# A change to a kernel

A Trainium2 kernel in raw Bass. Each change is traced through the code before it is run; then its result is given, and at the end why.

## The inputs

The reference program's inputs, by name, type and shape:

~~~text
L0_attn_x: float32 [4, 2048, 256]
L0_attn_qkv_w: float32 [768, 256]
L0_attn_qkv_b: float32 [768]
L0_attn_proj_w: float32 [256, 256]
L0_attn_proj_b: float32 [256]
L0_attn_projection_matrix: float32 [64, 16]
L0_ffn_ln_gamma: float32 [256]
L0_ffn_ln_beta: float32 [256]
L0_ffn_mu: float32 [256, 16, 16]
L0_ffn_scale: float32 [1]
L0_ffn_w1: float32 [16, 256, 64]
L0_ffn_b1: float32 [16, 64]
L0_ffn_w2: float32 [16, 64, 256]
L0_ffn_b2: float32 [16, 256]
L1_attn_Wq: float32 [256, 256]
L1_attn_Wk: float32 [256, 256]
L1_attn_Wv: float32 [256, 256]
L1_attn_Wo: float32 [256, 256]
L1_ffn_router_w: float32 [32, 256]
L1_ffn_expert_weights: float32 [32, 256, 256]
~~~

## The kernel

This version passes the check below. Parts that the changes do not touch are left out, as marked.

~~~python
import concourse.bass as bass
from concourse import mybir
from contextlib import ExitStack
import numpy as np
fp32 = mybir.dt.float32
bf16 = mybir.dt.bfloat16
ALU = mybir.AluOpType
ACT = mybir.ActivationFunctionType
AX = mybir.AxisListType.X
ds = bass.ds
B, N, D = 4, 2048, 256
P = 128
TPB = N // P
NT = B * TPB
H, HD = 16, 16
M = 64
DC = D // P
VW = 32
G = H // 4
E0, S0, HID = 16, 16, 64
NS = E0 * S0
E1 = 32
LN_EPS = 1e-5
FEAT_EPS = 1e-6
MASKED = -1e30
class Memory:
    def __init__(self, nc, ctx, stage):
        self.nc, self.ctx, self.stage, self.sems = nc, ctx, stage, []
    def sb(self, name, shape, dt=fp32):
        return self.ctx.enter_context(self.nc.sbuf_tensor(f"{self.stage}_{name}", shape, dt))
    def ps(self, name, shape, dt=fp32):
        return self.ctx.enter_context(self.nc.psum_tensor(f"{self.stage}_{name}", shape, dt))
    def sem(self, name):
        self.sems.append(self.ctx.enter_context(self.nc.semaphore(f"{self.stage}_{name}")))
        return self.sems[-1]
    def clear(self):
        with self.nc.Block() as block:
            @block.gpsimd
# ... lines 39 to 44 stand in the diff
    back(0, 0)
    with eng.Fori(1, TPB // 4) as q:
        front(q * 2, 0)
        back(q * 2 - 1, 1)
        front(q * 2 + 1, 1)
        back(q * 2, 0)
    back(TPB // 2 - 1, 1)
def newton_rstd(nc, dve, mean, rstd, st, scratch, ve_ready, root_ready, before, rounds=1):
    v = nc.vector
    t1, t2, ve, var = (scratch[n][:, 0:mean.shape[1]] for n in ("t1", "t2", "ve", "var"))
    v.tensor_tensor(mean, st[:, :, 1], st[:, :, 4], ALU.add)
    v.tensor_tensor(t1, st[:, :, 1], st[:, :, 4], ALU.subtract)
    v.tensor_tensor(var, st[:, :, 2], st[:, :, 5], ALU.add)
    dve.drain()
    v.tensor_scalar(mean, mean, 0.5, None, ALU.mult)
    v.tensor_tensor(t1, t1, t1, ALU.mult)
    v.tensor_scalar(var, var, 1.0 / D, None, ALU.mult)
    dve.drain()
    v.tensor_scalar(t1, t1, 0.25, None, ALU.mult)
    dve.drain()
# ... lines 65 to 93 left out
def linear_attention(nc, mem, io, keep, st):
    X, mean, rstd, ident = keep["X"], keep["mean"], keep["rstd"], keep["ident"]
# ... lines 96 to 150 left out
    def bank_user(unit, more):
        n = ring.index(unit) - 4
        while n >= 0 and ring[n][0] == "A" and not more:
            n -= 4
        return ring[n] if n >= 0 else None
    with ExitStack() as sub:
        m = Memory(nc, sub, "la")
        (z_ready, k_unit, k_by_act, k_by_dve, w_done, sub_done, exp_done, kf_ready, ft_used, kv_saved, kv_turned, kv_built,
         q_unit, q_by_act, q_by_dve, xb_done, seen) = (m.sem(n) for n in (
             "z_ready", "k_unit", "k_by_act", "k_by_dve", "w_done", "sub_done", "exp_done", "kf_ready", "ft_used", "kv_saved",
             "kv_turned", "kv_built", "q_unit", "q_by_act", "q_by_dve", "xb_done", "seen"))
        x_in, ve_ready, root_ready, zeroed, rc_ready, widened = (m.sem(n) for n in ("x_in", "ve_ready", "root_ready", "zeroed", "rc_ready", "widened"))
        pW = [m.ps(f"pW{i}", [P, 2, DC, 4 * M]) for i in range(2)]
        R = [m.ps(f"R{i}", [P, 512]) for i in range(4)]
        pKV = R[3][:, 0:G * M]
# ... lines 166 to 171 left out
        def _(sp):
# ... lines 173 to 189 left out
        def _(dve):
# ... lines 191 to 200 left out
            def functions(b):
# ... lines 202 to 208 left out
                def values(qd):
                    for w in range(2):
                        n = 8 * qd + 6 + w
                        dve.wait_ge(k_unit, b * KU + n + 1)
                        v.tensor_tensor(vx[qd % 2][:, 2 * w:2 * w + 2, :, 0:HD], R[k_bank(n)][:, :].rearrange("p (a h e) -> p a h e", a=2, h=H),
                                        vb[:, :].rearrange("p (h e) -> p h e", h=H).unsqueeze(1).broadcast_to([P, 2, H, HD]),
                                        ALU.add).then_inc(k_by_dve, 1)
                def centre(s):
                    dve.wait_ge(w_done, b * (2 * TPB) + s + 1)
                    src = pW[s % 2][:, :, :, :].rearrange("p r c (i m) -> p (r c i) m", m=M)
# ... lines 219 to 227 left out
                def build_kv():
                    dve.wait_ge(kv_turned, b + 1)
                    dve.wait_ge(made, NU_DE)
                    for g in range(2):
                        rows = slice(g * M, (g + 1) * M)
                        src = R[3][rows, 0:2 * P].rearrange("p (c e) -> p c e", e=VW)
# ... lines 234 to 237 left out
                def empty(unit):
# ... lines 239 to 252 left out
                    src = R[ring.index(unit) % 4]
# ... lines 254 to 273 left out
            def body(b, more):
                normalise, values, centre, build_kv, empty = functions(b)
                next_normalise, next_values = functions(b + 1)[:2]
                for s in range(LAST_SLOT + 1):
# ... lines 278 to 288 left out
                    for unit in q_slot.get(s, []):
                        if unit[0] not in ("Ea", "Eb", "A"):
                            empty(unit)
                    if more and s < TPB:
# ... lines 293 to 299 left out
                    if more and s == 2 * TPB - 1:
# ... lines 301 to 304 left out
                    if not more and s == 2 * TPB - 1:
                        done = slice(0, (B - 1) * TPB)
                        newton_rstd(nc, dve, mean[:, done], rstd[:, done], st[:, done, :], ln, ve_ready, root_ready, B, 2)
                    if more and s == 2 * TPB + 2:
                        next_normalise(1, range(4))
                if more:
# ... lines 311 to 313 left out
        def _(act):
# ... lines 315 to 331 left out
            sc.activation(ty, R[3][:, 0:NS], ACT.Copy).then_inc(mu_copied, 1)
# ... lines 333 to 338 left out
            def functions(b):
                def empty_k(n):
                    qd, kind, c = n // 8, n % 8 // 2, n % 2
                    act.wait_ge(k_unit, b * KU + n + 1)
                    if kind == 0:
                        last = sc.activation(zT[:, c, :], R[k_bank(n)][:, :], ACT.Copy)
                    elif kind == 1:
                        last = sc.activation(kT[qd % 2][:, c, :], R[k_bank(n)][:, :], ACT.Identity, bias=kb[:, c:c + 1])
                    else:
                        last = sc.activation(qT[:, qd, c, :], R[k_bank(n)][:, :], ACT.Identity, bias=qb[:, c:c + 1])
                    last.then_inc(k_by_act, 1)
                def empty_q(unit):
# ... lines 351 to 353 left out
                    if kind in ("Ea", "Eb"):
                        c = 0 if kind == "Ea" else 4
                        sc.activation(FT[x // 4 % 2][:, c:c + 4, x % 4 * P:(x % 4 + 1) * P], R[ring.index(unit) % 4][:, :].rearrange("p (c t) -> p c t", c=4),
                                      ACT.Copy, scale=0.125, bias=FEAT_EPS).then_inc(q_by_act, 1)
                    else:
                        act.wait_ge(rc_ready, b * (TPB // 4) + x)
                        sc.activation(dn[:, :], R[ring.index(unit) % 4][:, :], ACT.Copy, bias=FEAT_EPS).then_inc(q_by_act, 1)
# ... lines 361 to 373 left out
            def body(b, more):
                empty_k, empty_q, widen = functions(b)
                next_empty_k = functions(b + 1)[0]
                for s in range(LAST_SLOT + 1):
# ... lines 378 to 381 left out
                    if ("N", (s - TPB - 7) // 4, 0) in q_slot.get(s, []):
                        widen((s - TPB - 7) // 4)
                    for unit in q_slot.get(s, []):
# ... lines 385 to 391 left out
                    if s == TPB + 1:
                        act.wait_ge(ft_used, b * TPB + TPB)
                        sc.activation(kvs[:, :], pKV, ACT.Copy).then_inc(kv_saved, 1)
                    for unit in q_slot.get(s, []):
                        if unit[0] == "D":
                            empty_q(unit)
                        if unit[0] == "A" and more and unit[1] < 6:
                            next_empty_k(unit[1])
                    if more and s == 2 * TPB - 1:
                        act.wait_ge(ve_ready, b + 2)
                        sc.activation(ln["t2"][:, 0:TPB], ln["ve"][:, 0:TPB], ACT.Sqrt).then_inc(root_ready, 1)
                    if not more and s == 2 * TPB - 1:
# ... lines 404 to 408 left out
        def _(pool):
            g = nc.gpsimd
            ident, identb = keep["ident"], keep["identb"]
            g.memset(FM[:, :], 0.0).then_inc(made, 1)
            g.memset(ones[:, :], 1.0).then_inc(made, 1)
            g.memset(ident[:, :], 0.0).then_inc(made, 1)
            pool.wait_ge(made, IDENT - 1)
            g.affine_select(out=ident[:, :], in_=ident[:, :], compare_op=ALU.not_equal, fill=1.0,
                            base=0, pattern=[[-1, P]], channel_multiplier=1).then_inc(made, 1)
            pool.wait_ge(made, IDENT)
            g.tensor_copy(identb[:, :], ident[:, :]).then_inc(made, 1)
# ... lines 420 to 443 left out
                    pool.sem_inc(seen, 1)
                    nc.gpsimd.tensor_scalar(ft[s % 4][:, :], ft[s % 4][:, :], 0.125, FEAT_EPS, ALU.mult, ALU.add).then_inc(kf_ready, 1)
                    pool.wait_ge(z_ready, b * TPB + s + 1)
                    pool.sem_inc(seen, 1)
                    nc.gpsimd.tensor_tensor(X[:, ds(b * TPB + s, 1), :], X[:, ds(b * TPB + s, 1), :], pb[:, :].unsqueeze(1), ALU.add).then_inc(xb_done, 1)
        @block.tensor
        def _(pe):
            mm = nc.tensor.matmul
            def functions(b):
                def k_emptied(n):
                    if n % 8 < 6:
                        pe.wait_ge(k_by_act, b * KA + n // 8 * 6 + n % 8 + 1)
                    else:
                        pe.wait_ge(k_by_dve, b * KD + n // 8 * 2 + n % 8 - 5)
                def q_emptied_wait(unit):
                    by_act, count = q_emptied(unit)
                    pe.wait_ge(*((q_by_act, b * QA + count + 1) if by_act else (q_by_dve, b * QD + count + 1)))
                def make_k(n):
                    qd, kind, c = n // 8, n % 8 // 2, n % 2
                    out = R[k_bank(n)]
# ... lines 464 to 469 stand in the diff
                    elif kind < 3:
                        if b == 0 and n == 2:
                            pe.wait_ge(w_sem, WEIGHTS)
                        col = (0, D, 0)[kind] + c * P
                        pe.wait_ge(k_by_act, b * KA + 6 * qd + 2)
                        for a in range(DC):
                            last = mm(out[:, :], W[:, a, col:col + P], zT[:, a, :], start=(a == 0), stop=(a == DC - 1))
                    else:
                        for w in range(2):
                            f = 2 * c + w
                            for a in range(DC):
                                last = mm(out[:, w * D:(w + 1) * D], zT[:, a, f * P:(f + 1) * P], W[:, a, 2 * D:3 * D],
                                          start=(a == 0), stop=(a == DC - 1))
                    last.then_inc(k_unit, 1)
                def exponents(s):
                    qd, f = s % TPB // 4, s % 4
                    pe.wait_ge(k_by_act, b * KA + 6 * qd + (4 if s < TPB else 6))
                    pe.wait_ge(sub_done, b * (2 * TPB) + s + 1)
                    src = kT[qd % 2] if s < TPB else qT[:, qd]
                    for c in range(DC):
                        for r in range(2):
                            rows = slice(64 * r, 64 * r + 64)
                            last = mm(pW[s % 2][:, r, c, :], src[rows, c, f * P:(f + 1) * P], FM[rows, :], start=True, stop=True)
# ... lines 493 to 495 left out
                    pe.wait_ge(kf_ready, b * TPB + s + 1)
                    pe.wait_ge(k_by_dve, b * KD + 2 * qd + 2)
                    for blk in range(2):
                        for g in range(2):
                            for j in range(4):
                                h = 8 * blk + 2 * j + g
                                last = mm(pKV[32 * j:32 * j + 32, (2 * blk + g) * M:(2 * blk + g + 1) * M],
                                          vx[qd % 2][:, f, h, :], ft[s % 4][:, feature_column(h):feature_column(h) + M],
                                          start=False, stop=True, skip_group_check=True)
                    last.then_inc(ft_used, 1)
                def make_q(unit, more):
                    kind, x, h = unit
                    n = ring.index(unit)
                    out = R[n % 4]
                    user = bank_user(unit, more)
                    if user is not None and user[0] == "A":
                        functions(b + 1)[1](user[1])
                    elif user is not None:
                        q_emptied_wait(user)
                    elif n == 3:
# ... lines 516 to 521 stand in the diff
                            last = nc.tensor.transpose(out[:, c * P:(c + 1) * P], ft[x % 4][:, feature_column(2 * k):feature_column(2 * k) + P], ident[:, :])
                        last.then_inc(q_unit, 1)
                    elif kind in ("D", "N"):
                        q_emptied_wait(("Eb", 4 * x + 3, 0))
                        for c in range(8) if kind == "D" else range(4 * h, 4 * h + 4):
                            j = c % 4
                            last = mm(out[32 * j:32 * j + 32, :], (NU if kind == "N" else DE)[:, c, :], FT[x % 2][:, c, :],
# ... lines 529 to 534 stand in the diff
                            for c in range(DC):
                                last = mm(out[:, w * D:(w + 1) * D], oT[x % 2][:, c, f * P:(f + 1) * P], PW[:, c, :],
                                          start=(c == 0), stop=(c == DC - 1))
                        last.then_inc(q_unit, 1)
                return make_k, k_emptied, exponents, add_kv, q_emptied_wait, make_q
            def first(b):
                pe.wait_ge(made, IDENT)
                pe.wait_ge(mu_squared, 1)
                for c in range(DC):
                    last = mm(R[3][:, 0:NS], ones[:, :], sq[:, c, :], start=(c == 0), stop=(c == DC - 1))
                last.then_inc(mu_summed, 1)
                make_k, k_emptied = functions(b)[:2]
                for n in range(8):
                    users = [o for o in range(n) if k_bank(o) == k_bank(n)]
                    if users:
                        k_emptied(users[-1])
                    make_k(n)
            def body(b, more):
                make_k, k_emptied, exponents, add_kv, q_emptied_wait, make_q = functions(b)
                next_make_k, next_k_emptied = functions(b + 1)[:2]
                pe.wait_ge(q_by_act, b * QA + 1)
                pe.wait_ge(q_by_dve, b * QD + 1)
                k_emptied(5)
                k_emptied(7)
                if b == 0:
                    pe.wait_ge(made, ZEROS)
                    pe.wait_ge(mu_copied, 1)
                    pe.wait_ge(fm_sem, 8 * 16)
                mm(pKV, zeros[:, 0:P], zeros[:, :], start=True, stop=True)
                for s in range(LAST_SLOT + 1):
                    if s < 2 * TPB:
                        exponents(s)
                    nxt = (s // 4 + 1) * 8 + s % 4 * 2
                    if nxt < KU:
                        make_k(nxt)
                        make_k(nxt + 1)
# ... lines 571 to 579 stand in the diff
                    for unit in q_slot.get(s, []):
                        if unit[0] != "A":
                            make_q(unit, more)
                        elif more:
                            user = bank_user(unit, True)
                            (next_k_emptied(user[1]) if user[0] == "A" else q_emptied_wait(user))
                            next_make_k(unit[1])
            batches(pe, first, body)
    m.sems.extend(mem.sems)
    m.clear()
def soft_mixture(nc, mem, io, keep, st):
    X, mean, rstd, ident = keep["X"], keep["mean"], keep["rstd"], keep["ident"]
    mu, ones, gam, bet, scol = keep["mu"], keep["ones"], keep["gam"], keep["bet"], keep["scol"]
    QT, PB = TPB // 4, TPB // 2
    NP = E0 // 2
    w1, w2 = mem.sb("w1", [P, DC, E0, HID]), mem.sb("w2", [P, NP, D])
    b1, b2 = mem.sb("b1", [P, NP]), mem.sb("b2", [P, 2, D])
    ln = {n: mem.sb(f"ln_{n}", [P, NT]) for n in ("t1", "t2", "ve", "var")}
    RING = 5 * TPB // 2
    XN = mem.sb("XN", [P, RING, D + 2])
# ... lines 600 to 608 left out
    Hs, Hp = mem.sb("Hs", [P, NP, S0]), mem.sb("Hp", [P, NP, 2 * S0])
# ... lines 610 to 624 left out
    PARTS = [(b, p, n) for b in range(B) for n in [2 if b == 0 else 4] for p in range(PB // n)]
    def at(b, t):
        return (b * TPB + t) % RING
    def part_of(b, i):
        return next(k for k, (pb, p, n) in enumerate(PARTS) if pb == b and i // n == p)
    EARLY = PB + PB // 2
    XN_AT = {}
    for w, (lo, hi) in enumerate(((EARLY, 3 * PB), (3 * PB, 4 * PB))):
        for g in range(lo, hi):
            XN_AT.setdefault((w, (g - lo) * 6 // (hi - lo)), []).append(g)
    PARTS_AT = {(0, 2): [part_of(1, 4)], (0, 5): [part_of(2, 0), part_of(2, 4)], (1, 5): [part_of(3, 0), part_of(3, 4)]}
    with ExitStack() as sub:
        m = Memory(nc, sub, "sm")
        (loads, ve_ready, root_ready, xn_ready, squared, ss_ready, ss_root, rn_ready, t_done, t_out, p_done, l_out, cm_ready, cm_turned,
         dg_ready, mr_ready, sub_done, ed_ready, ed_used, si_ready, si_turned, siT_ready, h_done, hs_ready, hp_ready, so_done, so_ready,
         c_ready, x_ready, nrm_ready) = (m.sem(n) for n in (
             "loads", "ve_ready", "root_ready", "xn_ready", "squared", "ss_ready", "ss_root", "rn_ready", "t_done", "t_out", "p_done",
             "l_out", "cm_ready", "cm_turned", "dg_ready", "mr_ready", "sub_done", "ed_ready", "ed_used", "si_ready", "si_turned",
             "siT_ready", "h_done", "hs_ready", "hp_ready", "so_done", "so_ready", "c_ready", "x_ready", "nrm_ready"))
        pT = [m.ps(f"pT{u}", [P, DC, 2 * P]) for u in range(2)]
# ... lines 645 to 651 stand in the diff
        def _(sp):
            for dst, src in ((w1[:, 0, :, :], io["w1"][:, 0:P, :].rearrange("e p h -> p e h")),
                             (w1[:, 1, :, :], io["w1"][:, P:D, :].rearrange("e p h -> p e h")),
                             (w2[0:HID, :, :], io["w2"].rearrange("(k a) h d -> a h k d", a=2)[0]),
                             (w2[HID:P, :, :], io["w2"].rearrange("(k a) h d -> a h k d", a=2)[1]),
                             (b1[0:HID, :], io["b1"].rearrange("(k a) h -> a h k", a=2)[0]),
                             (b1[HID:P, :], io["b1"].rearrange("(k a) h -> a h k", a=2)[1])):
                with nc.allow_non_contiguous_dma(reason="a bias as columns, once"):
                    sp.dma_start(dst, src).then_inc(loads, 16)
            for e in range(E0):
                rows = slice(e % 8 * S0, (e % 8 + 1) * S0)
                sp.dma_start(b2[rows, e // 8, :], io["b2"][e].partition_broadcast(S0)).then_inc(loads, 16)
            sp.wait_ge(loads, LOADED)
            for c in range(3):
                sp.dma_start(keep["W"][:, :, c * D:(c + 1) * D],
                             io[("WqT", "WkT", "WvT")[c]].rearrange("(c p) n -> p c n", p=P)).then_inc(loads, 16)
            for dst, src in ((keep["cos"], io["cos"]), (keep["sin"], io["sin"])):
                sp.dma_start(dst[:, :, :], src.rearrange("(t p) j -> p t j", p=P)).then_inc(loads, 16)
            sp.wait_ge(loads, LOADS)
        @block.vector
        def _(dve):
# ... lines 673 to 717 left out
            def add(b, i):
# ... lines 719 to 722 left out
                for u in range(2):
                    last = v.scalar_tensor_tensor(X[:, t + u:t + u + 1, :], pL[UNITS.index(("C", b, i)) % 2][:, u:u + 1, :], rr[:, t + u:t + u + 1],
                                                  X[:, t + u:t + u + 1, :], ALU.mult, ALU.add)
                last.then_inc(x_ready, 1)
# ... lines 727 to 747 left out
            for b in range(B):
                def between(k):
                    if b == 0 and k < QT:
                        row_maxima_of(0, k)
                    for g in XN_AT.get((b, k), []):
                        normalise(g)
                    for part in PARTS_AT.get((b, k), []):
# ... lines 755 to 761 left out
                v.tensor_reduce(ccol[:, :], pM[:, 0, :].rearrange("p (h q) -> p h q", h=2), AX, ALU.max)
                dve.drain()
                for h in range(2):
                    last = v.tensor_scalar(dg[:, h, :], ident[:, :], ccol[:, h:h + 1], None, ALU.mult)
# ... lines 766 to 768 left out
                v.tensor_copy(mrow[:, :], pM[:, 1, :])
# ... lines 770 to 790 left out
                v.tensor_tensor(Hs[:, :, :], pH[:, :, :], b1[:, :].unsqueeze(2).broadcast_to([P, NP, S0]), ALU.add).then_inc(hs_ready, 1)
# ... lines 792 to 807 left out
        def _(act):
# ... lines 809 to 825 left out
            def turned(n):
# ... lines 827 to 829 left out
                sc.activation(xT[n % 3][:, :, :], pT[n % 2][:, :, :], ACT.Copy).then_inc(t_out, 1)
            def scale_logits(n):
# ... lines 832 to 836 left out
                for u in range(2):
                    t = b * TPB + 2 * i + u
                    last = sc.activation(L[b % 2][:, 2 * i + u, :], pL[n % 2][:, u, :], ACT.Copy, scale=rn[:, t:t + 1])
# ... lines 840 to 873 left out
            for b in range(B):
                def between(k):
                    if b + 1 < B and k < AHEAD:
                        unit(UNITS.index(("A", b + 1, k)))
                    for g in XN_AT.get((b, k), []):
                        square(g)
                    if k != 5:
                        for part in PARTS_AT.get((b, k), []):
# ... lines 882 to 900 left out
                sc.activation(siT[:, :, :], pM[:, :, :], ACT.Copy).then_inc(siT_ready, 1)
                between(4)
                act.wait_ge(hs_ready, b + 1)
                for a in range(2):
                    rows = slice(a * HID, (a + 1) * HID)
                    last = sc.activation(Hp[rows, :, a * S0:(a + 1) * S0], Hs[rows, :, :], ACT.Gelu)
                last.then_inc(hp_ready, 1)
                between(5)
                for part in PARTS_AT.get((b, 5), []):
                    take_root(part)
                if b + 1 == B:
                    turned(UNITS.index(LAST_C))
                for kind, ub, i in rest(b):
                    unit(UNITS.index((kind, ub, i)))
                    if kind == "C" and i + 3 < PB:
                        weights(b, i + 3)
        @block.tensor
        def _(pe):
            mm = nc.tensor.matmul
            def turn(n):
                kind, b, i = UNITS[n]
                if n >= 2:
                    pe.wait_ge(t_out, n - 1)
                pe.wait_ge(xn_ready if kind == "A" else c_ready, b * PB + i + 1)
                for u in range(2):
                    for c in range(DC):
                        src = XN[:, at(b, 2 * i + u), c * P:(c + 1) * P] if kind == "A" else C[(b * PB + i) % 3][:, u, c * P:(c + 1) * P]
                        last = nc.tensor.transpose(pT[n % 2][:, c, u * P:(u + 1) * P], src, ident[:, :])
                last.then_inc(t_done, 1)
            def product(n):
                kind, b, i = UNITS[n]
# ... lines 932 to 939 stand in the diff
                        last = mm(pL[n % 2][:, u, :], xT[n % 3][:, c, u * P:(u + 1) * P], (mu if kind == "A" else SO)[:, c, :],
                                  start=(c == 0), stop=(c == DC - 1))
                last.then_inc(p_done, 1)
            def unit(n):
# ... lines 944 to 949 stand in the diff
            for b in range(B):
                def between(k):
# ... lines 952 to 957 stand in the diff
                            t = 4 * q + j
# ... lines 959 to 969 stand in the diff
                last.then_inc(mr_ready, 1)
                between(1)
                collect(0)
                collect(1)
                between(2)
                collect(2)
                collect(3)
                between(3)
                pe.wait_ge(si_ready, b + 1)
                for h in range(2):
                    for c in range(DC):
                        last = nc.tensor.transpose(pM[:, c, h * P:(h + 1) * P], si[:, h, c * P:(c + 1) * P], ident[:, :])
                last.then_inc(si_turned, 1)
                between(4)
                pe.wait_ge(loads, LOADED)
                pe.wait_ge(siT_ready, b + 1)
                for e in range(E0):
                    k, a = e // 2, e % 2
                    for c in range(DC):
                        last = mm(pH[a * HID:(a + 1) * HID, k, :], w1[:, c, e, :], siT[:, c, e * S0:(e + 1) * S0],
# ... lines 990 to 995 stand in the diff
                    last = mm(pA[h][32 * j:32 * j + 32, 0:D], Hp[:, k, :], w2[:, k, :], start=True, stop=True)
                last.then_inc(so_done, 1)
                if b + 1 == B:
                    turn(UNITS.index(LAST_C))
                for u in rest(b):
                    unit(UNITS.index(u))
    m.clear()
ROOM = 55.0 / HD ** -0.5
LOOSE = 124.0 / HD ** -0.5
def project_qkv(nc, mem, io, keep, nn, st):
    X, mean, rstd, ident = keep["X"], keep["mean"], keep["rstd"], keep["ident"]
    W, cos, sin = keep["W"], keep["cos"], keep["sin"]
    ln = {n: mem.sb(f"ln_{n}", [P, TPB]) for n in ("t1", "t2", "ve", "var")}
    z = [mem.sb(f"z{f}", [P, D]) for f in range(4)]
    zT = [mem.sb(f"zT{f}", [P, DC, P]) for f in range(4)]
    xc = [mem.sb(f"xc{u}", [P, 2 * D]) for u in range(2)]
    xs = [mem.sb(f"xs{u}", [P, 2 * D]) for u in range(2)]
    rqk = [mem.sb(f"rqk{f}", [P, G, 2, 4 * HD]) for f in range(4)]
    rv = [mem.sb(f"rv{f}", [P, H // 2, 3 * HD]) for f in range(4)]
# ... lines 1015 to 1023 left out
    pT = [mem.ps(f"pT{u}", [P, DC, P]) for u in range(2)]
    pQK = [mem.ps(f"pQK{u}", [P, 2 * D]) for u in range(2)]
    pV = [mem.ps(f"pV{u}", [P, D]) for u in range(2)]
    pR = [mem.ps(f"pR{u}", [P, G, P]) for u in range(2)]
# ... lines 1028 to 1030 left out
    BH = B * H
# ... lines 1032 to 1037 left out
    pK, pM, pG = pT[0][0:BH, 0, :], pT[1][:, 0, 0:BH], pV[0][0:1, 0:P]
# ... lines 1039 to 1044 left out
    with nc.Block() as block:
        @block.sync
        def _(sp):
# ... lines 1048 to 1089 left out
        def _(dve):
# ... lines 1091 to 1138 left out
            v.tensor_scalar(dg[:, :], ident[0:BH, 0:BH], kcol[:, 0:1], None, ALU.mult).then_inc(dg_ready, 1)
            dve.wait_ge(spread, 1)
            for b in range(B):
                last = v.tensor_tensor(bd[:, b * TPB:(b + 1) * TPB, :], q2[:, b * TPB:(b + 1) * TPB, :],
                                       pM[:, b * H:(b + 1) * H].unsqueeze(1).broadcast_to([P, TPB, H]), ALU.mult)
# ... lines 1144 to 1162 left out
        def _(pool):
# ... lines 1164 to 1201 left out
        def _(act):
# ... lines 1203 to 1205 left out
            def turn(q, f):
                act.wait_ge(turned, q * 4 + f + 5)
                nc.scalar.activation(zT[f][:, :, :], pT[f % 2][:, :, :], ACT.Copy).then_inc(zT_ready, 1)
            def value(q, f):
                act.wait_ge(v_done, q * 4 + f + 1)
                act.wait_ge(v_stored[f], q * 16 + 16)
                nc.scalar.activation(rv[f][:, :, :].rearrange("p x (a e) -> p x a e", a=3)[:, :, 0::2, :],
                                     pV[f % 2][:, :].rearrange("p (x a e) -> p x a e", a=2, e=HD), ACT.Copy).then_inc(v_ready, 1)
# ... lines 1214 to 1248 left out
        def _(pe):
# ... lines 1250 to 1252 left out
            def turn(q, f):
                pe.wait_ge(z_ready, q * 4 + f + 1)
                pe.wait_ge(zT_ready, q * 4 + f + 1)
                for c in range(DC):
                    last = nc.tensor.transpose(pT[f % 2][:, c, :], z[f][:, c * P:(c + 1) * P], ident[:, :])
                last.then_inc(turned, 1)
            def project(q, f):
                pe.wait_ge(zT_ready, q * 4 + f + 3)
                pe.wait_ge(rot_ready, q * 4 + f + 1)
                for c in range(DC):
                    last = mm(pQK[f % 2][:, :], zT[f][:, c, :], W[:, c, 0:2 * D], start=(c == 0), stop=(c == DC - 1))
                last.then_inc(qk_done, 1)
                pe.wait_ge(v_ready, q * 4 + f + 1)
                for c in range(DC):
                    last = mm(pV[f % 2][:, :], zT[f][:, c, :], W[:, c, 2 * D:3 * D], start=(c == 0), stop=(c == DC - 1))
                last.then_inc(v_done, 1)
            def turn_qk(q, f):
                pe.wait_ge(rec_ready, q * 4 + f + 3)
                pe.wait_ge(qkT_ready, q * 4 + f + 1)
                for g in range(G):
                    last = nc.tensor.transpose(pR[f % 2][:, g, :], rqk[f][:, g, :, :].rearrange("p q e -> p (q e)"), ident[:, :])
                last.then_inc(rqk_turned, 1)
            def quad(q, before):
                for f in range(4):
                    turn(q, f)
                    if f:
                        project(q, f - 1)
# ... lines 1280 to 1285 stand in the diff
            for f in range(4):
# ... lines 1287 to 1298 stand in the diff
KS = KR + 3
VC = 6 * HD
VCOL = (0, HD, 3 * HD, 4 * HD)
def split_terms(v, dve, parts, src):
    v.tensor_copy(parts[:, 0, :], src)
    dve.drain()
    v.tensor_tensor(src, src, parts[:, 0, :], ALU.subtract)
    dve.drain()
    v.tensor_copy(parts[:, 1, :], src)
    dve.drain()
    return v.tensor_tensor(parts[:, 2, :], src, parts[:, 1, :], ALU.subtract)
def load_terms(sp, keep, n, QT, KT, cols, done, which=range(12)):
    src = keep["terms"]
    for k in which:
        x, slot = k % 2, k // 2
        dst, terms = ((QT, TERMS_Q), (KT, TERMS_K))[x]
        rows = src[ds(n, 1), terms[slot], x * 64:(x + 1) * 64, cols].rearrange("i (h e) n -> (i e) h n", h=4)
        sp.dma_start(dst[slot * HD:(slot + 1) * HD, :, cols], rows).then_inc(done, 16)
def row_maxima(nc, mem, io, keep):
    nmax, identb, need_max = keep["nmax"], keep["identb"], keep["need_max"]
# ... lines 1319 to 1325 left out
    pS = [mem.ps(f"pS{s}", [P, 1024]) for s in range(3)]
# ... lines 1327 to 1329 left out
    with nc.Block() as block:
        @block.gpsimd
        def _(pool):
# ... lines 1333 to 1337 left out
        def _(sp):
# ... lines 1339 to 1352 left out
        def _(dve):
            need = dve.value_load(need_max[0:1, 0:1], min_val=0, max_val=1)
            with dve.If(need > 0):
# ... lines 1356 to 1359 left out
                with dve.Fori(0, B * G) as n:
# ... lines 1361 to 1364 left out
                    for i, (t, h, k) in enumerate(units):
                        width = min(1024, (t + 1) * P - k * 1024)
                        dve.wait_ge(scored, n * U + i + 1)
                        v.tensor_reduce(pm[:, t, h, k:k + 1], pS[i % 3][:, 0:width], AX, ALU.max).then_inc(reduced, 1)
# ... lines 1369 to 1373 left out
        def _(pe):
            need = pe.value_load(need_max[0:1, 0:1], min_val=0, max_val=1)
            with pe.If(need > 0):
                pe.wait_ge(made, 2)
                with pe.Fori(0, B * G) as n:
                    pe.wait_ge(terms_in, n * 192 + 192)
                    for i, (t, h, k) in enumerate(units):
                        width = min(1024, (t + 1) * P - k * 1024)
                        pe.wait_ge(reduced, n * U + i + 1)
                        for c in range(0, width, 512):
# ... lines 1384 to 1386 left out
                            last = nc.tensor.matmul(pS[i % 3][:, c:c + w], QT[0:KR, h, t * P:(t + 1) * P],
                                                    KT[0:KR, h, key:key + w], start=True, stop=not diag)
                            if diag:
                                last = nc.tensor.matmul(pS[i % 3][:, c + w - P:c + w], identb[:, :], mask[:, :], start=False, stop=True)
# ... lines 1391 to 1397 left out
def attention(nc, mem, io, keep):
    ident, nmax = keep["ident"], keep["nmax"]
# ... lines 1400 to 1406 left out
    UNITS, PLACE = [], {}
# ... lines 1408 to 1423 left out
    MASKS = [u for u, (n, *_) in enumerate(UNITS) if STEPS[n][1] >= 4 * STEPS[n][0]]
# ... lines 1425 to 1438 left out
    pS = [mem.ps(f"pS{s}", [P, 2, 512]) for s in range(3)]
    pO = [mem.ps(f"pO{s}", [P, 512]) for s in range(2)]
    shT = pS[0][:, :, :].rearrange("p b n -> p (b n)")
# ... lines 1442 to 1448 left out
    with nc.Block() as block:
        @block.gpsimd
        def _(pool):
            def body(it, par, j, more):
# ... lines 1453 to 1465 left out
        def _(sp):
# ... lines 1467 to 1493 left out
            def first():
# ... lines 1495 to 1504 left out
                sp.dma_start(keep["R"], io["routerT"].rearrange("(c p) n -> p c n", p=P)).then_inc(tail_loaded, 16)
            def body(it, par, j, more):
                n = it + 1
                if more:
# ... lines 1509 to 1513 left out
                if more:
# ... lines 1515 to 1521 left out
                if more:
# ... lines 1523 to 1526 left out
                if more:
# ... lines 1528 to 1537 left out
        def _(dve):
# ... lines 1539 to 1556 left out
            def first():
                for x, a in enumerate((slice(0, P), slice(P, 8 * P))):
                    src = shT[:, a] if x else pS[1][:, 0, 0:P]
# ... lines 1560 to 1567 left out
            def body(it, par, j, more):
# ... lines 1569 to 1572 left out
                if more:
# ... lines 1574 to 1576 left out
                if more:
# ... lines 1578 to 1583 left out
        def _(act):
            act.sem_inc(exp_done, 3)
            def body(it, par, j, more):
                for u, (n, heads, banks, width) in enumerate(UNITS):
# ... lines 1588 to 1590 left out
                    nc.scalar.activation(PT[u % 6][:, 0:banks, 0:width], pS[u % 3][:, 0:banks, 0:width], ACT.Exp,
# ... lines 1592 to 1594 left out
        def _(pe):
# ... lines 1596 to 1598 left out
            def scores(it, par, j, n):
# ... lines 1600 to 1608 left out
                for u, (of, heads, banks, width) in enumerate(UNITS):
# ... lines 1610 to 1612 left out
                    for h in heads:
                        _, b, col = PLACE[n, h]
                        for r in range(0, P, 32):
                            last = mm(pS[u % 3][r:r + 32, b, col:col + 512 - off], KT[par][0:KS, h, kb * P + r:kb * P + r + 32],
                                      QT[par][0:KS, h, c * 512 + off:(c + 1) * 512], start=True, stop=True)
                    last.then_inc(scored, 1)
            def values(it, par, j, n):
                c, kb = STEPS[n]
                off = max(0, kb - 4 * c) * P
                u = PLACE[n, 3][0]
                if n == 0 and it:
                    pe.wait_ge(v_loaded[par], (j + par) * 16)
                if kb == 0:
                    pe.wait_ge(out_copied, it * QC + c + 1)
                if kb >= 4 * c:
                    pe.wait_ge(masked, it * NM + MASKS.index(u) + 1)
                else:
                    pe.wait_ge(exp_done, it * NU + u + 4)
                for h in range(4):
                    u, b, col = PLACE[n, h]
                    last = mm(pO[c % 2][32 * h:32 * h + 32, off:512], V[par][:, kb, VCOL[h]:VCOL[h] + 32],
                              PT[u % 6][:, b, col:col + 512 - off], start=(kb == 0), stop=(kb == 4 * c + 3))
                last.then_inc(pv_done, 1)
            def first():
                for a in range(8):
                    out = pS[1][:, 0, 0:P] if a == 0 else shT[:, a * P:(a + 1) * P]
# ... lines 1639 to 1644 stand in the diff
                        scores(0, 0, 0, n)
            def body(it, par, j, more):
                for i, turn in enumerate(TURNS):
                    if i + LAG < NTURN:
                        for n in TURNS[i + LAG]:
                            scores(it, par, j, n)
                    elif more:
                        for n in TURNS[i + LAG - NTURN]:
                            scores(it + 1, 1 - par, j + par, n)
                    for n in turn:
                        values(it, par, j, n)
            iterations(first, body)
TAIL = ((0, TPB), (TPB, 2 * TPB), (3 * TPB, TPB))
BLOCKS = [2 * tiles + E1 for _, tiles in TAIL]
def tail(nc, mem, io, keep, st):
    X, mean, rstd, ident = keep["X"], keep["mean"], keep["rstd"], keep["ident"]
    wt, dest, which = keep["wt"], keep["dest"], keep["which"]
    i32 = mybir.dt.int32
    NB, NX, NY, NS_, NO = 4, 4, 2, 4, 8
    ALL = sum(BLOCKS)
    base = [sum(BLOCKS[:g]) for g in range(len(TAIL))]
    group_of = [g for g, n in enumerate(BLOCKS) for _ in range(n)]
# ... lines 1667 to 1669 left out
    NP, AP = NT // 2, ALL // 2
    WIDE = BLOCKS[0] // 2
    W = mem.sb("W", [P, DC, E1, D])
    Wo, R, Rc = keep["Wo"], keep["R"], mem.sb("Rc", [P, DC, E1])
# ... lines 1674 to 1683 left out
    M = [[mem.sb(f"M{k}{u}", [P, TPB, E1], bf16) for u in range(2)] for k in range(2)]
# ... lines 1685 to 1697 left out
    w_loaded, projected, x_ready, turned, xT_ready, l_done, l_taken, made, summed, rc_ready = (mem.sem(n) for n in (
        "w_loaded", "projected", "x_ready", "turned", "xT_ready", "l_done", "l_taken", "made", "summed", "rc_ready"))
# ... lines 1700 to 1711 left out
    bank = [mem.ps(f"bank{n}", [P, 512]) for n in range(8)]
    pP, pTn, pL, pRk, pC = bank[0:3], bank[3:7], bank[5], bank[6], bank[7]
    def pT(n):
        return pTn[n % 2] if n < NP + WIDE else pTn[n % 4]
# ... lines 1716 to 1727 left out
    with nc.Block() as block:
        @block.sync
        def _(sp):
# ... lines 1731 to 1748 left out
            def load(q):
# ... lines 1750 to 1752 left out
                if q >= NX:
                    sp.wait_ge(turned, NP + (q - NX + 1) * NB // 2)
# ... lines 1755 to 1770 left out
        def _(pool):
# ... lines 1772 to 1813 left out
        def _(dve):
# ... lines 1815 to 1820 left out
            def add(p):
                dve.wait_ge(projected, p + 1)
                v.tensor_tensor(X[:, 2 * p:2 * p + 2, :], X[:, 2 * p:2 * p + 2, :], pP[p % 3][:, :].rearrange("p (a d) -> p a d", a=2), ALU.add).then_inc(x_ready, 1)
# ... lines 1824 to 1832 left out
            def scaled(b):
                dve.wait_ge(l_done, (b + 1) * TPB // 2)
                v.tensor_tensor(A(L[b % 2]), pL[:, :].rearrange("p (t e) -> p t e", e=E1), wide(rstd[:, tiles_of(b)]), ALU.mult).then_inc(l_taken, 1)
# ... lines 1836 to 1938 left out
            for p in range(NP):
                add(p)
                if p == 0:
# ... lines 1942 to 1945 left out
                    for c in range(DC):
                        last = v.scalar_tensor_tensor(Rc[:, c, :], pC[:, 0:E1], -1.0 / D, R[:, c, :], ALU.mult, ALU.add)
# ... lines 1948 to 1999 left out
        def _(act):
            s = nc.scalar
            def turn(n):
                act.wait_ge(turned, n + 1)
                if n >= NP + 4:
                    act.wait_ge(multiplied, n - NP - 3)
                elif n >= 4:
                    act.wait_ge(l_done, n - 3)
                s.activation(xT[n % 4][:, :, :, :].rearrange("p a c t -> p (a c t)"), pT(n)[:, :], ACT.Copy).then_inc(xT_ready, 1)
# ... lines 2009 to 2025 left out
            def restore(t):
                for g, (t0, _) in enumerate(TAIL):
# ... lines 2028 to 2030 left out
            for n in range(NP):
# ... lines 2032 to 2035 left out
                if n % 8 == 7 and n < NP - 8:
# ... lines 2037 to 2042 left out
            for j in range(AP):
                while following <= min(j + lead(j), AP - 1):
                    turn(NP + following)
# ... lines 2046 to 2064 left out
        def _(pe):
            mm = nc.tensor.matmul
            def project(p):
# ... lines 2068 to 2070 left out
                if p >= 3:
                    pe.wait_ge(x_ready, p - 2)
# ... lines 2073 to 2077 left out
            def turn(n, src):
                for w in range(2):
                    for a in range(DC):
                        last = nc.tensor.transpose(pT(n)[:, (w * DC + a) * P:(w * DC + a + 1) * P], src[:, w, a * P:(a + 1) * P], ident[:, :])
                last.then_inc(turned, 1)
            def logits(p):
# ... lines 2084 to 2088 left out
                for w in range(2):
                    for a in range(DC):
                        t = 2 * p + w
                        last = mm(pL[:, t % TPB * E1:(t % TPB + 1) * E1], xT[p % 4][:, w, a, :], Rc[:, a, :], start=(a == 0), stop=(a == DC - 1))
# ... lines 2093 to 2101 left out
            def turn_which(g):
                pe.wait_ge(wcol_ready, g + 1)
                nc.tensor.transpose(pC[0:1, P:2 * P], wcol[:, :], ident[:, :]).then_inc(which_turned, 1)
            def turn_pair(j):
                q, n = 2 * j // NB, NP + j
# ... lines 2107 to 2113 left out
                    pe.wait_ge(xT_ready, n - 3)
                turn(n, xin[q % NX][:, 2 * j % NB:2 * j % NB + 2, :])
            def multiply(j):
                g = group_of[2 * j]
                if 2 * j == base[g]:
                    pe.wait_ge(which_ready, g + 1)
                pe.wait_ge(xT_ready, NP + j + 1)
                if j >= 3:
                    pe.wait_ge(y_ready, j - 2)
                for w in range(2):
                    e = pe.value_load(which[0:1, 2 * j + w:2 * j + w + 1], min_val=0, max_val=E1 - 1)
                    for a in range(DC):
                        last = mm(pP[j % 3][:, w * D:(w + 1) * D].unsqueeze(1), xT[(NP + j) % 4][:, w, a, :], W[:, a, ds(e, 1), :], start=(a == 0), stop=(a == DC - 1))
                last.then_inc(multiplied, 1)
            for n in range(NP + 2):
                if n < NP:
                    project(n)
                if n == 0:
                    pe.wait_ge(made, 6)
                    for c in range(DC):
# ... lines 2134 to 2142 stand in the diff
                if n == 13:
                    rank(0)
                if n == 16:
                    turn_which(0)
                if n == 21:
                    rank(1)
                if n == 29:
                    rank(2)
            turn_which(1)
            pe.wait_ge(w_loaded, 2 * DC * 8 * 16)
            following = 0
            for j in range(AP):
                while following <= min(j + lead(j), AP - 1):
                    turn_pair(following)
                    following += 1
                multiply(j)
                if j == 12:
                    rank(3)
                if j == 16:
                    turn_which(2)
def build(nc, io):
    with ExitStack() as ctx:
        mem = Memory(nc, ctx, "all")
        keep = {"X": mem.sb("X", [P, NT, D]), "ident": mem.sb("ident", [P, P]), "identb": mem.sb("identb", [P, P], bf16),
# ... lines 2167 to 2187 left out
        keep["Wo"], keep["R"] = keep["W"][:, :, 0:D], keep["W"][:, :, D:D + E1]
# ... lines 2189 to 2242 left out
~~~

## The check

Each version is built for the chip and then run in the instruction-level simulator with its race detector on. The run must end, and the outputs must be finite and agree with the reference within bounds. A version can fail by a data race, a semaphore race, a deadlock, NaN or inf, wrong values, a read of memory that it has not written, or a refusal by the build. The simulator fills memory that was never written with NaN and refuses most reads of bytes that still belong to an earlier tile.

## Change 1, to the kernel above

~~~diff
--- before.py
+++ after.py
@@ -39,6 +39,9 @@
             def _(pool):
                 for s in self.sems:
                     pool.sem_clear(s)
+def idle_turns(nc, out, ident, n):
+    for _ in range(n):
+        nc.tensor.transpose(out, ident[:, :], ident[:, :])
 def in_pairs(eng, front, back):
     front(0, 0)
     front(1, 1)
@@ -464,6 +467,8 @@
                     if n >= 11:
                         k_emptied(n - 3)
                     if kind == 0:
+                        if n == 0:
+                            idle_turns(nc, out[:, 0:P] if b else pW[0][:, 0, 0, 0:P], ident, 36 if b else 24)
                         pe.wait_ge(z_ready, b * TPB + 4 * qd + 4)
                         for f in range(4):
                             last = nc.tensor.transpose(out[:, f * P:(f + 1) * P], z[:, f, c * P:(c + 1) * P], ident[:, :])
@@ -516,6 +521,8 @@
                         pe.wait_ge(kv_built, b + 1)
                     if kind in ("Ea", "Eb"):
                         if kind == "Ea":
+                            if x == TPB - 1 and not more:
+                                idle_turns(nc, out[:, 0:P], ident, 28)
                             pe.wait_ge(exp_done, b * (2 * TPB) + TPB + x + 1)
                         for c in range(4):
                             k = c + (4 if kind == "Eb" else 0)
@@ -529,6 +536,8 @@
                                       start=kind == "N" or c < 4, stop=kind == "N" or c >= 4)
                         last.then_inc(q_unit, 1)
                     else:
+                        if x == 3 and h == 0 and not more:
+                            idle_turns(nc, out[:, 0:P], ident, 20)
                         pe.wait_ge(q_by_dve, b * QD + q_emptied(("N", x, 1))[1] + 1)
                         for w in range(2):
                             f = 2 * h + w
@@ -571,9 +580,10 @@
                     if 2 <= s < TPB + 2:
                         add_kv(s - 2)
                     if s == TPB + 2:
-                        pe.wait_ge(kv_saved, b + 1)
                         pe.wait_ge(k_by_act, b * KA + KA)
                         pe.wait_ge(k_by_dve, b * KD + KD)
+                        idle_turns(nc, R[3][:, 0:P], ident, 11)
+                        pe.wait_ge(kv_saved, b + 1)
                         for h in range(2):
                             last = nc.tensor.transpose(R[3][:, h * P:(h + 1) * P], kvs[:, h * P:(h + 1) * P], ident[:, :])
                         last.then_inc(kv_turned, 1)
@@ -645,7 +655,8 @@
         pL = [m.ps(f"pL{u}", [P, 2, NS]) for u in range(2)]
         pA = [m.ps(f"pA{h}", [P, 512]) for h in range(2)]
         pM = m.ps("pM", [P, 2, NS])
-        pH = m.ps("pH", [P, NP, S0])
+        pHb = m.ps("pH", [P, 512])
+        pH, pI = pHb[:, 0:NP * S0].rearrange("p (k s) -> p k s", k=NP), pHb[:, 512 - P:512]
         block = sub.enter_context(nc.Block())
         LOADED, LOADS = 16 * (6 + E0), 16 * (6 + E0 + 5)
         @block.sync
@@ -932,8 +943,12 @@
                 if n >= 2:
                     before, ob, oi = UNITS[n - 2]
                     pe.wait_ge(l_out if before == "A" else x_ready, ob * PB + oi + 1)
+                if n == 0:
+                    idle_turns(nc, pL[0][:, 0, 0:P], ident, 14)
                 pe.wait_ge(t_out, n + 1)
                 if kind == "C":
+                    if i == 0 and b < 2:
+                        idle_turns(nc, pL[n % 2][:, 0, 0:P], ident, 12)
                     pe.wait_ge(so_ready, b + 1)
                 for u in range(2):
                     for c in range(DC):
@@ -944,6 +959,7 @@
                 if n + 1 < NU and UNITS[n + 1] != LAST_C:
                     turn(n + 1)
                 product(n)
+            idle_turns(nc, pI, ident, 32)
             turn(0)
             for n in range(PB):
                 unit(n)
@@ -952,6 +968,7 @@
                     if b + 1 < B and k < AHEAD:
                         unit(UNITS.index(("A", b + 1, k)))
                 def collect(q):
+                    idle_turns(nc, pI, ident, {(0, 0): 12, (0, 2): 24, (3, 0): 16}.get((b, q), 0))
                     pe.wait_ge(ed_ready, b * QT + q + 1)
                     for j in range(4):
                         for h in range(2):
@@ -959,11 +976,14 @@
                             last = mm(pA[h][:, 0:D + 1], Ed[q % 2][:, j, h * P:(h + 1) * P], XN[:, at(b, t), 0:D + 1],
                                       start=(t == 0), stop=(t == TPB - 1))
                     last.then_inc(ed_used, 1)
+                if b == 0:
+                    idle_turns(nc, pI, ident, 26)
                 pe.wait_ge(cm_ready, b + 1)
                 for h in range(2):
                     last = nc.tensor.transpose(pM[:, 0, h * P:(h + 1) * P], cm[:, h * P:(h + 1) * P], ident[:, :])
                 last.then_inc(cm_turned, 1)
                 between(0)
+                idle_turns(nc, pI, ident, (14, 11, 9, 24)[b])
                 pe.wait_ge(dg_ready, b + 1)
                 for h in range(2):
                     last = mm(pM[:, 1, h * P:(h + 1) * P], ones[:, :], dg[:, h, :], start=True, stop=True)
@@ -990,6 +1010,8 @@
                                   start=(c == 0), stop=(c == DC - 1))
                 last.then_inc(h_done, 1)
                 between(5)
+                if b == 0:
+                    idle_turns(nc, pM[:, 0, 0:P], ident, 11)
                 pe.wait_ge(hp_ready, b + 1)
                 for k in range(NP):
                     h, j = k // 4, k % 4
@@ -1280,6 +1302,7 @@
                     if before is not None:
                         turn_qk(before, f)
                 project(q, 3)
+            idle_turns(nc, pT[0][:, 0, :], ident, 26)
             quad(0, None)
             with pe.Fori(1, NQ) as q:
                 quad(q, q - 1)
@@ -1287,12 +1310,15 @@
                 turn_qk(NQ - 1, f)
             pe.wait_ge(zT_ready, NT + 2)
             pe.wait_ge(v_ready, NT + 2)
+            idle_turns(nc, pV[1][:, 0:P], ident, 16)
             pe.wait_ge(km_ready, 1)
             nc.tensor.transpose(pK, km[:, :], ident[:, :]).then_inc(km_turned, 1)
             pe.wait_ge(dg_ready, 1)
             nc.tensor.matmul(pM, ones[:, :], dg[:, :], start=True, stop=True).then_inc(spread, 1)
+            idle_turns(nc, pV[1][:, 0:P], ident, 26)
             pe.wait_ge(gap_ready, 1)
             nc.tensor.transpose(pG, gap[:, :], ident[:, :]).then_inc(gap_turned, 1)
+            idle_turns(nc, pV[1][:, 0:P], ident, 24)
 TERMS_Q = (0, 0, 0, 1, 1, 2)
 TERMS_K = (0, 1, 2, 0, 1, 0)
 KR = 6 * HD
@@ -1639,6 +1665,7 @@
                     last = nc.tensor.transpose(out, nmax[:, 2 * a:2 * a + 2, :, :].rearrange("p i h t -> p (i h t)"), ident[:, :])
                     if a in (0, 7):
                         last.then_inc(sh_turned, 1)
+                idle_turns(nc, pS[2][:, 0, 0:P], ident, 18)
                 pe.wait_ge(sh_split, 2)
                 for turn in TURNS[:LAG]:
                     for n in turn:
@@ -2134,9 +2161,11 @@
                         last = mm(pC[:, 0:E1], ones[:, :], R[:, c, :], start=(c == 0), stop=(c == DC - 1))
                     last.then_inc(summed, 1)
                 if 1 <= n < NP + 1:
-                    pe.wait_ge(x_ready, n)
                     if n >= 3:
                         pe.wait_ge(xT_ready, n - 2)
+                    if n in (13, 17, 21, 26):
+                        idle_turns(nc, pT(n - 1)[:, 0:P], ident, 12)
+                    pe.wait_ge(x_ready, n)
                     turn(n - 1, X[:, 2 * n - 2:2 * n, :])
                 if n >= 2:
                     logits(n - 2)
~~~

### Trace

1. Hunks in order.
 - `idle_turns(nc, out, ident, n)`: a new helper issuing n TensorE transposes of `ident` into `out`, with no wait and no increment.
 - `make_k`, n == 0: 24 turns into `pW[0]` (b = 0), or 36 into `R[k_bank(0)]`.
 - `make_q`, Ea, x = 15, last batch: 28 turns into `out`.
 - `make_q`, last branch, x = 3, h = 0, last batch: 20 turns into `out`.
 - `body`, s == TPB + 2: `kv_saved` wait moved below the two k waits, with 11 turns into `R[3][:, 0:P]` before it.
 - `soft_mixture`: `pH` becomes a view of a full bank `pHb`; `pI` is its last 128 columns; turns go into `pI`, `pL` and `pM`.
 - `project_qkv`: turns into `pT[0]` and `pV[1]`.
 - `attention`: 18 turns into `pS[2]`.
 - `tail`: `x_ready` wait moved below the `xT_ready` wait, with 12 turns into `pT(n - 1)` between them at four values of n.

2. Operand legality. Output is PSUM fp32 `[P, 128]`; inputs are `ident`, fp32 in SBUF. A TensorE transpose with an identity writes PSUM, which is the existing form of use. In `first`, `pe.wait_ge(made, IDENT)` precedes `make_k(0)`, and that count is reached by the `affine_select` or a later step; the existing transposes of `z` rely on the same wait for `ident`.

3. `make_k` n = 0. For b = 0 the target is `pW[0]`, whose first real writer is `exponents(0)` on PE, later in `body`. No reader exists until its `w_done`. For a following batch, `next_make_k(0)` is preceded by `q_emptied_wait(user)` or `next_k_emptied`, so the bank's previous reader has finished. `batches` is not printed, so whether b is a Python integer at `if b` is not visible; existing `b == 0` tests also branch on it.

4. `make_q`. Both insertions stand after the `user` wait at the top of `make_q`, the target is the same `out` that the unit is about to write, and `last.then_inc(q_unit, 1)` comes only after the real writes. No consumer is released early.

5. The slot s = TPB + 2 = 18. `pKV = R[3][:, 0:G * M]` with G = 4, M = 64: columns 0 to 255 of `R[3]`. The idle target `R[3][:, 0:P]` is columns 0 to 127, so it overwrites half of `pKV`. Who reads `pKV`? ScalarE, at its slot 17:
`act.wait_ge(ft_used, b * TPB + TPB)` then `sc.activation(kvs[:, :], pKV, ACT.Copy).then_inc(kv_saved, 1)`.
Take b = 0: the copy may begin only at `ft_used` = 16, raised by `add_kv(15)`, which PE issues at its own slot 17.

6. Question: does another wait order the turns after that copy?
 - `pe.wait_ge(k_by_act, b * KA + KA)`: this counts `empty_k` calls. PE makes k units while `nxt = (s // 4 + 1) * 8 + s % 4 * 2` is below KU. With four groups of tokens and eight units each, KU is 32, and the last pair is nxt = 30 at s = 11. Their emptying waits only on `k_unit`; it does not wait on the copy of `pKV`, whose increment is a different semaphore.
 - `k_by_dve` counts `values`, on VectorE, with no link to that copy.
 - `exponents(18)` waits `sub_done` >= 19. That is incremented on behalf of `centre`, which waits `w_done`; this printed chain contains no `kv_saved`. The remainder of `centre` is not printed.
 - `add_kv(15)` waits `kf_ready` (Pool) and `k_by_dve`, both before `ft_used` reaches 16, hence before the copy can start.
 - `kv_built` is waited for only at the first q unit in bank 3, which comes after the turning.
Every printed wait can be met before the copy. In the old code `pe.wait_ge(kv_saved, b + 1)` came before any write to `R[3]`; that edge now comes after 11 writes.

7. Consequence. After `add_kv(15)` PE runs `exponents(18)`, then the turns, while ScalarE independently waits for `ft_used`, runs its slot and reads columns 0 to 255. The read and the write touch the same bytes of one bank on two engines with no order. The Trainium skill's PSUM page states that TensorE writing and ScalarE reading the same bank and quadrant at once is a collision that the hardware does not arbitrate. If the turns land first, `kvs` receives identity values in half its columns; the race itself is present on any schedule.

8. `soft_mixture`. `pI` shares a bank with `pH`, which VectorE reads for `Hs`. PE's `hp_ready` wait at b follows `hs_ready` through ScalarE's Gelu, so that read is over before the next batch's `pI` turns. `pH` groups are opened and closed after `siT_ready`, with no `pI` turn between them. The `pM` turns at b = 0 follow PE's wait on `siT_ready`, after ScalarE's copy. The `pL` turns follow the `l_out`/`x_ready` wait, or are the first use.

9. `project_qkv`. `pV[1]` turns follow `v_ready` NT + 2, which covers the last value copy. The final 24 run while another engine may read `pG` in `pV[0]`; whether those two 1 KiB tensors share a bank is not shown. `attention`: `pS[2]` is not yet used, since `shT` is `pS[0]` and the other output is `pS[1]`.

10. `tail`. At n = 13, `xT_ready` >= 11 covers the copy of turn 10, the previous user of `pTn[0]`, which turn 12 takes. The `x_ready` wait still precedes the real turn.

11. Weighing. Step 5's conflict is certain, occurs in the first batch of the first printed stage, and is an unordered write against a read in `R[3]`. Wrong `kvs` values would follow, but the race detector should meet the unordered access first. The forecast is a data race on `pKV`.

Verdict before the run: it fails with a data race (chance of passing: 4 in 100).

### Result

The version failed with a data race.

~~~text
PsumBankConflict: PSUM bank conflict (core 0): Activation READ(la_R3) and the earlier PE WRITE(la_R3) both use PSUM bank 7, partitions 0-31, and nothing orders them: the earlier instruction is PE instruction #466 and engine Activation is only synchronized with PE instructions through #451.
Prior Instruction I-3244 :  PE Matmult out=[dt.float32@la_R3_set:[[512, 128], [1, 128]]] in=[dt.float32@all_ident_set:[[128, 128], [1, 128]], dt.float32@all_ident_set:[[128, 128], [1, 128]]] start_tensor_calc=True stop_tensor_calc=True is_transpose=True tile_size=(128, 128) tile_position=(0, 0) 
Current Instruction I-1602 : ACT Activation wait:S[la_ft_used]>=16 out=[dt.float32@la_kvs_set:[[256, 128], [1, 256]]] in=[dt.float32@la_R3_set:[[512, 128], [1, 256]], 0, 1, 0] func=ActivationFunctionType.Copy  update:S[la_kv_saved]++1
~~~

## Trying a fix

Steps 5 to 7 found it: PE #466 is one of the 11 `R[3]` turns, the Activation read is the `pKV` copy, and #451 is likely the last matmul of `add_kv(15)`. Turns need a bank free before `kv_saved`; both k waits likely free `R[0]`.

~~~diff
--- before.py
+++ after.py
@@ -583,5 +583,5 @@
                         pe.wait_ge(k_by_act, b * KA + KA)
                         pe.wait_ge(k_by_dve, b * KD + KD)
-                        idle_turns(nc, R[3][:, 0:P], ident, 11)
+                        idle_turns(nc, R[0][:, 0:P], ident, 11)
                         pe.wait_ge(kv_saved, b + 1)
                         for h in range(2):
~~~

The first write to `R[3]` follows `kv_saved` again, and the turns still precede that wait. The risk is a q unit already in `R[0]`; 466 - 451 = 15 matches four matmuls of `exponents(18)` plus 11 turns, so slot 17 likely makes none. Later units overwrite `R[0]` on PE before releasing a reader. Turns in later stages, not yet reached, could still hide a fault. Chance of passing: 84 in 100.

The patched version passed the check.

The pass confirms that the 11 turns can stay before `kv_saved` once they leave `R[3]`; it was not run on a chip. The patch cures the fault without an added wait. That `R[0]` is free there rested on the left-out `q_slot`. The forecast's "The first write to `R[3]`" is too wide: `mm(pKV, zeros[:, 0:P], zeros[:, :], start=True, stop=True)` comes earlier. Turns in `R[3]` below the `kv_saved` wait would also be ordered, but would not fill that wait.

## Why change 1 failed

The rule comes from the Trainium skill's PSUM page: two engines on one bank and quadrant collide without arbitration, so the order must be kept by bank and quadrant (by bank is the simple form), not by address. Before the change, `pe.wait_ge(kv_saved, b + 1)` gave that order to every write of `R[3]` after `add_kv(15)`. A run on a chip could go wrong: where the accesses overlap, that page reports wrong reads and an error.

The trace in hindsight. Steps 5 and 6 decided it: the turns overlap `pKV`, and none of the printed waits before them depends on the copy. One sentence of step 6 is too wide: in the old code `first`, the zeroing `mm(pKV, ...)` and `add_kv` all wrote `R[3]` before the `kv_saved` wait, so it came only before any write after `add_kv(15)`. The conclusion of step 6 is unaffected.

Step 6 rested partly on left-out lines: the value of KU and the remainder of `centre` are not printed. The message settles the doubt about a hidden order, since nothing ordered the pair.

Step 9 left open whether `pV[0]` and `pV[1]` share a bank. The patched version keeps those 24 turns and passed, so the simulator found no conflict there; the chip is not settled by that.

To carry over. When filler matmuls are put before a wait that has been moved down, check whether that wait was the one guarding their target PSUM bank against another engine's access. Waits left above replace it only if what they count comes after that access.
